# A change to a kernel

A Trainium2 kernel in Tile. Each change is traced through the code before it is run; then its result is given, and at the end why.

## The inputs

From the reference program:

~~~python
kernel_name = 'mk_perceiver_d4_seqx_r4_ac1f24'
~~~

The reference program's inputs, by name, type and shape:

~~~text
x: float32 [16, 64, 256]
ctx_768: float32 [16, 1024, 192]
mask_BxS2_bk0: bool [16, 1024]
L0_xattn_Wq: float32 [256, 256]
L0_xattn_Wk: float32 [256, 192]
L0_xattn_Wv: float32 [256, 192]
L0_xattn_Wo: float32 [256, 256]
L0_attn_ln_w: float32 [256]
L0_attn_ln_b: float32 [256]
L0_attn_in_proj_w: float32 [1288, 256]
L0_attn_conv_w: float32 [768, 4]
L0_attn_conv_b: float32 [768]
L0_attn_dt_bias: float32 [8]
L0_attn_A_log: float32 [8]
L0_attn_D: float32 [8]
L0_attn_norm_w: float32 [512]
L0_attn_out_proj_w: float32 [256, 512]
L0_ffn_gate_w: float32 [8, 256]
L0_ffn_up_w: float32 [8, 256, 256]
L0_ffn_up_b: float32 [8, 256]
L0_ffn_down_w: float32 [8, 256, 256]
L0_ffn_down_b: float32 [8, 256]
L0_ffn_sh_up_w: float32 [256, 256]
L0_ffn_sh_up_b: float32 [256]
L0_ffn_sh_down_w: float32 [256, 256]
L0_ffn_sh_down_b: float32 [256]
L1_xattn_Wq: float32 [256, 512]
L1_xattn_Wk: float32 [192, 512]
L1_xattn_Wv: float32 [192, 512]
L1_xattn_Wo: float32 [512, 256]
L1_xattn_bo: float32 [256]
L1_attn_norm_w: float32 [256]
L1_attn_in_proj_w: float32 [1024, 256]
L1_attn_in_proj_b: float32 [1024]
L1_attn_conv_w: float32 [512, 512, 4]
L1_attn_conv_b: float32 [512]
L1_attn_out_proj_w: float32 [256, 512]
L1_attn_out_proj_b: float32 [256]
L1_attn_A_log: float32 [512, 16]
L1_attn_D_param: float32 [512]
L1_attn_dt: float32 [512]
L1_attn_B_param: float32 [512, 16]
L1_attn_C_param: float32 [512, 16]
L1_ffn_gate_w: float32 [8, 256]
L1_ffn_w1: float32 [8, 256, 1024]
L1_ffn_b1: float32 [8, 1024]
L1_ffn_w2: float32 [8, 1024, 256]
L1_ffn_b2: float32 [8, 256]
L2_xattn_Wq: float32 [256, 512]
L2_xattn_Wk: float32 [192, 512]
L2_xattn_Wv: float32 [192, 512]
L2_xattn_Wo: float32 [512, 256]
L2_xattn_bo: float32 [256]
L2_attn_in_proj_w: float32 [1024, 256]
L2_attn_conv_w: float32 [512, 1, 4]
L2_attn_conv_b: float32 [512]
L2_attn_x_proj_w: float32 [48, 512]
L2_attn_dt_proj_w: float32 [512, 16]
L2_attn_dt_proj_b: float32 [512]
L2_attn_A_log: float32 [512, 16]
L2_attn_D: float32 [512]
L2_attn_norm_w: float32 [512]
L2_attn_out_proj_w: float32 [256, 512]
L2_ffn_gate_w: float32 [8, 256]
L2_ffn_correction_bias: float32 [8]
L2_ffn_Wg: float32 [8, 256, 128]
L2_ffn_Wu: float32 [8, 256, 128]
L2_ffn_Wd: float32 [8, 128, 256]
L2_ffn_Wg_s: float32 [256, 128]
L2_ffn_Wu_s: float32 [256, 128]
L2_ffn_Wd_s: float32 [128, 256]
L3_xattn_ln_x_g: float32 [192]
L3_xattn_ln_x_b: float32 [192]
L3_xattn_ln_l_g: float32 [256]
L3_xattn_ln_l_b: float32 [256]
L3_xattn_qn_g: float32 [64]
L3_xattn_kn_g: float32 [64]
L3_xattn_Wq: float32 [256, 256]
L3_xattn_Wkv: float32 [512, 192]
L3_xattn_Wlkv: float32 [512, 256]
L3_xattn_Wo: float32 [256, 256]
L3_xattn_bo: float32 [256]
L3_attn_Wq: float32 [256, 256]
L3_attn_Wk: float32 [256, 256]
L3_attn_Wv: float32 [256, 256]
L3_attn_Wo: float32 [256, 256]
L3_ffn_wg: float32 [256, 8]
L3_ffn_w1: float32 [8, 256, 1024]
L3_ffn_b1: float32 [8, 1024]
L3_ffn_w2: float32 [8, 1024, 256]
L3_ffn_b2: float32 [8, 256]
~~~

## The kernel

This version passes the check below. Parts that the changes do not touch are left out, as marked.

~~~python
from contextlib import ExitStack
import concourse.bass as bass
import concourse.tile as tile
from concourse import bass_utils, mybir
from concourse._compat import with_exitstack
from concourse.masks import make_identity
F32 = mybir.dt.float32
U8 = mybir.dt.uint8
AF = mybir.ActivationFunctionType
ALU = mybir.AluOpType
AX = mybir.AxisListType
PSUM = bass.MemoryType.PSUM
P = 128
B, TQ, D = 16, 64, 256
N = B * TQ
NT = N // P
S, C = 1024, 192
C1 = C - P
NKC = S // P
class Table:
    def __init__(self, *entries):
        self.at, self.n = {}, 0
# ... lines 23 to 41 left out
def bc(ap, axis, n):
    ap = ap.unsqueeze(axis)
    shape = list(ap.shape)
    shape[axis] = n
    return ap.to_broadcast(shape)
class Queue:
    def __init__(self, then, engine):
        self.then, self.engine = then, engine
# ... lines 50 to 55 left out
class Net:
    def __init__(self, ctx, tc, a):
# ... lines 58 to 61 left out
        self.resid = ctx.enter_context(tc.tile_pool(name="resid", bufs=1))
        self.wpool = ctx.enter_context(tc.tile_pool(name="w", bufs=5))
        self.small = ctx.enter_context(tc.tile_pool(name="small", bufs=2))
# ... lines 65 to 79 left out
        self.xnT = self.resid.tile([P, 2, N], F32, name="xnT")
# ... lines 81 to 115 left out
    def add_row(self, name, pool):
        lo, hi = ROWS.at[name]
        row = pool.tile([P, D], F32, name="row")
        self.nc.scalar.dma_start(out=row, in_=self.a["prow"][:, lo:hi].to_broadcast([P, D]))
        order = mybir.DependencyInfo(mybir.DependencyClass.NoSync, mybir.DependencyReason.DATA)
        for t in range(NT):
            ins = self.nc.gpsimd.tensor_tensor(self.X[:, t, :], self.X[:, t, :], row, ALU.add)
            self.tc.add_manual_dep(ins.ins, self.last_root.ins.name, order, reason="after the norm")
# ... lines 124 to 130 left out
    def in_order(self, ins, engine="pe"):
# ... lines 132 to 140 left out
    def mm(self, out, lhsT, rhs, start=True, stop=True):
        self.in_order(self.nc.tensor.matmul(out, lhsT=lhsT, rhs=rhs, start=start, stop=stop))
    def tr(self, out, in_):
        self.in_order(self.nc.tensor.transpose(out, in_, self.ident))
    def copy(self, i, out, in_):
        if i % 2 == 0:
            self.nc.vector.tensor_copy(out, in_)
        else:
            self.nc.scalar.copy(out, in_)
# ... lines 150 to 155 left out
    def layernorm(self, dst, src, eps=1e-5, twice=None, then=None):
        nc = self.nc
        st = self.small.tile([P, NT, 6], F32, tag="st", name="st")
# ... lines 159 to 203 left out
    def ctx_sigma(self, b, cx):
        nc = self.nc
        st = self.small.tile([P, NKC, 6], F32, tag="st", name="st")
# ... lines 207 to 214 left out
        nc.vector.tensor_reduce(nm, ps, AX.X, ALU.max, negate=True)
        nc.scalar.activation(out, ps, AF.Exp, bias=nm, accum_out=sm)
        nc.vector.reciprocal(sm, sm)
        nc.vector.tensor_scalar(out, out, sm, None, ALU.mult)
    def transpose_keys(self, dst, pr, pool):
        for jh in range(2):
            pt = pool.tile([P, 512], F32, tag="t", name="pst")
# ... lines 222 to 225 left out
    def xattn_direct(self, L):
        nc, tc, a = self.nc, self.tc, self.a
        dve, act = self.queue("dve", nc.vector), self.queue("act", nc.scalar)
        H = 16
        wq = self.w(a[f"{L}_Wq"].rearrange("(k p) n -> p k n", p=P), [P, 2, D], "wq")
        wk = self.w(a[f"{L}_Wk"].rearrange("(k p) n -> p k n", p=P), [P, 2, D], "wk")
        wv = self.w(a[f"{L}_Wv"].rearrange("(k p) n -> p k n", p=P), [P, 2, D], "wv")
        wo = self.w(a[f"{L}_Wo"].rearrange("(k p) n -> p k n", p=P), [P, 4, D], "wo")
        with ExitStack() as es:
            one = es.enter_context(tc.tile_pool(name=f"{L}one", bufs=1))
            two = es.enter_context(tc.tile_pool(name=f"{L}two", bufs=2))
            thr = es.enter_context(tc.tile_pool(name=f"{L}thr", bufs=3))
            ps_s = es.enter_context(tc.tile_pool(name=f"{L}ps_s", bufs=2, space=PSUM))
            ps_t = es.enter_context(tc.tile_pool(name=f"{L}ps_t", bufs=3, space=PSUM))
            ps_o = es.enter_context(tc.tile_pool(name=f"{L}ps_o", bufs=1, space=PSUM))
            own = one.tile([P, 2], F32, name="own")
# ... lines 242 to 245 left out
            vs = []
# ... lines 247 to 251 left out
            qb = one.tile([P, 2, B, 2, TQ], F32, name="qb")
            for g in range(2):
                for m in range(2):
# ... lines 255 to 259 left out
                    src = ps.rearrange("p (b q) -> p b q", q=TQ)
# ... lines 261 to 265 left out
            def project(b, piece):
# ... lines 267 to 271 left out
                if piece < 2:
# ... lines 273 to 275 left out
                    for n in range(2):
                        rows = slice(n * 64, (n + 1) * 64)
# ... lines 278 to 281 left out
                else:
# ... lines 283 to 288 left out
                    for i in range(2):
                        for n in range(2):
                            rows, jj = slice(n * 64, (n + 1) * 64), 2 * jh + i
# ... lines 292 to 303 left out
            def scores(b, c):
                pss = [ps_s.tile([P, S], F32, tag="s", name="pss") for _ in range(2)]
                m = c // 2
                for n in range(2):
                    cols = slice(n * 512, (n + 1) * 512)
                    for e in range(2):
                        r = ((2 * c + e) % 4) * 32
                        ql = qb[r : r + 32, m, b].rearrange("p h q -> p (h q)")
# ... lines 312 to 317 left out
            def exps(ps, nm):
                pr = thr.tile([P, S], F32, tag="pr", name="pr", bufs=4)
                sm = self.small.tile([P, 1], F32, tag="sm", name="sm", bufs=4)
                act.activation(pr, ps, AF.Exp, bias=nm, accum_out=sm)
                return pr, sm
# ... lines 323 to 325 left out
            def transposes(dst, pr):
                for jh, copy in enumerate((dve.tensor_copy, act.copy)):
                    pt = ps_t.tile([P, 512], F32, tag="t", name="pst")
# ... lines 329 to 357 left out
            pss = scores(0, 0)
# ... lines 359 to 362 left out
            for i, (b, c) in enumerate(steps):
# ... lines 364 to 366 left out
                if ahead:
                    pss = scores(*ahead)
                    nms[0] = least(pss[0])
                pT = thr.tile([P, NKC, 2, P], F32, tag="pT", name="pT")
# ... lines 371 to 394 left out
    def xattn_folded(self, L):
        nc, tc, a = self.nc, self.tc, self.a
        H, DK = 8, 64
        wq = self.w(a[f"{L}_Wq"].rearrange("(k p) n -> p k n", p=P), [P, 2, 512], "wq")
        wkT = self.w(a[f"{L}_WkT"].rearrange("(k p) n -> p k n", p=P), [P, 4, 2 * P], "wkT")
        wv = self.w(a[f"{L}_Wv"].rearrange("(k p) n -> p k n", p=P), [P, 2, 512], "wv")
# ... lines 401 to 403 left out
        with ExitStack() as es:
            one = es.enter_context(tc.tile_pool(name=f"{L}one", bufs=1))
            two = es.enter_context(tc.tile_pool(name=f"{L}two", bufs=2))
            thr = es.enter_context(tc.tile_pool(name=f"{L}thr", bufs=3))
            ps_s = es.enter_context(tc.tile_pool(name=f"{L}ps_s", bufs=2, space=PSUM))
            ps_t = es.enter_context(tc.tile_pool(name=f"{L}ps_t", bufs=2, space=PSUM))
# ... lines 410 to 413 left out
            def queries(g, m):
                tok = slice(g * T, (g + 1) * T)
                qT = qTs[m] = two.tile([P, T], F32, tag="qT", name="qT")
                ps = ps_t.tile([P, T], F32, tag="t", name="psq")
                for k in range(2):
                    self.mm(ps, wq[:, k, m * P : (m + 1) * P], self.xnT[:, k, tok], k == 0, k == 1)
                nc.scalar.mul(qT, ps, float(DK**-0.5))
            def fold(g, m):
# ... lines 422 to 424 left out
                pss = [ps_s.tile([P, 1024], F32, tag="s", name="psqw") for _ in range(2)]
# ... lines 426 to 448 left out
                pTs[b] = two.tile([P, NKC, 512], F32, tag="pT", name="pT")
            def scores(b, r):
# ... lines 451 to 455 left out
                ql = [qw[:, i, b % G, 2 * r : 2 * r + 2, :].rearrange("p h q -> p (h q)") for i in range(2)]
# ... lines 457 to 459 left out
                for n in range(2):
                    cols, rows = slice(n * 512, (n + 1) * 512), slice(n * 64, (n + 1) * 64)
                    self.mm(ps[:, cols], ql[1][rows], c1[rows, :], False, True)
                pr = thr.tile([P, S], F32, tag="pr", name="pr")
                self.softmax(pr, ps)
                return pr
            def values(b, r):
# ... lines 467 to 471 left out
                for j in (2 * r, 2 * r + 1):
                    rows = slice((j % 2) * 64, (j % 2 + 1) * 64)
# ... lines 474 to 505 left out
            pr = scores(0, 0)
            for i, (b, r) in enumerate(steps):
# ... lines 508 to 532 left out
                pr = nxt
# ... lines 534 to 538 left out
    def mamba2(self):
# ... lines 540 to 542 left out
        HD, NH, T = 64, 8, TQ
# ... lines 544 to 549 left out
        with ExitStack() as es:
# ... lines 551 to 555 left out
            upto, after = (one.tile([P, T], F32, name=n) for n in ("upto", "after"))
# ... lines 557 to 585 left out
            pss, accs = {}, {}
# ... lines 587 to 602 left out
            def taps(c):
                src = pss[c].rearrange("p (b t) -> p b t", t=T)
# ... lines 605 to 694 left out
            tile_ps = es.enter_context(tc.tile_pool(name=f"{L}ps", bufs=1, space=PSUM))
# ... lines 696 to 698 left out
            def scores(t):
                tok = slice(t * P, (t + 1) * P)
# ... lines 701 to 728 left out
            def transposed(t):
                pt = tile_ps.tile([P, 512], F32, tag="t", name="pt")
# ... lines 731 to 793 left out
    def mamba_conv(self):
# ... lines 795 to 802 left out
        with ExitStack() as es:
# ... lines 804 to 808 left out
            row = one.tile([P, D], F32, name="row")
# ... lines 810 to 878 left out
            def toeplitz(i, more):
                T = two.tile([P, TB, TQ], F32, tag="T", name="T", bufs=4)
# ... lines 881 to 927 left out
    def mamba1(self):
# ... lines 929 to 931 left out
        NS, G, TK, LAG = 16, 2, 512, 3
        NG = NS // G
# ... lines 934 to 937 left out
        with ExitStack() as es:
# ... lines 939 to 956 left out
            pss, accs = {}, {}
# ... lines 958 to 971 left out
            def taps(c):
                src = pss[c].rearrange("p (b t) -> p b t", t=TQ)
# ... lines 974 to 1008 left out
            for c in range(4):
# ... lines 1010 to 1012 left out
                ):
                    tc.add_manual_dep(ins.ins, self.last_root.ins.name, order, reason="after the norm")
            for dA in dAs:
                ins = nc.gpsimd.memset(dA, 0.0)
                tc.add_manual_dep(ins.ins, self.last_root.ins.name, order, reason="after the norm")
# ... lines 1018 to 1056 left out
            def decays(i):
                hf, g, c = units[i]
                src = dls[c][:, hf * TK : (hf + 1) * TK].rearrange("p (b s) -> p b s", s=TQ)[:, :, 1:]
# ... lines 1060 to 1091 left out
            for c in range(4):
# ... lines 1093 to 1095 left out
                for hf in range(2):
                    pt = mid.tile([P, 512], F32, tag="m", name="ptd")
# ... lines 1098 to 1109 left out
            thr = es.enter_context(tc.tile_pool(name=f"{L}thr", bufs=3))
# ... lines 1111 to 1134 left out
            def add(i, n):
                hf, g, c = units[i]
                tok = slice(hf * TK, (hf + 1) * TK)
# ... lines 1138 to 1145 left out
            def roots(hf):
                pf = ps_f.tile([P, 512], F32, tag="f", name="pf")
                for t in range(4):
                    tok = slice((4 * hf + t) * P, (4 * hf + t + 1) * P)
# ... lines 1150 to 1193 left out
    def xattn3(self):
# ... lines 1195 to 1197 left out
        H, KT = 4, NKC + 1
        KEYS = KT * P
# ... lines 1200 to 1203 left out
        with ExitStack() as es:
# ... lines 1205 to 1208 left out
            ps_s = es.enter_context(tc.tile_pool(name=f"{L}ps_s", bufs=1, space=PSUM))
            d_off = dram.tile([B, KEYS], F32, name="d_off")
            mask8 = two.tile([B, S], U8, tag="pr", name="mask8")
            nc.scalar.dma_start(out=mask8, in_=a["mask"])
            off = two.tile([B, S], F32, tag="pr", name="off")
# ... lines 1214 to 1243 left out
            qb = one.tile([P, 2, B, 2, TQ], F32, name="qb")
# ... lines 1245 to 1247 left out
            same = one.tile([P, P], F32, name="same")
            nc.gpsimd.memset(same, 0.0)
            for h in range(2):
                r = slice(h * 64, (h + 1) * 64)
# ... lines 1252 to 1254 left out
            for i in range(2):
                for lst, nm in ((kks, "kk"), (vvs, "vv")):
                    x = one.tile([P, KT, H, 64], F32, name=f"{nm}{i}")
                    nc.gpsimd.memset(x[64 - 64 * i : 128 - 64 * i, NKC], 0.0)
                    lst.append(x)
            ctxs, offs, kvl, st, late = {}, {}, {}, {}, []
            def square(x, n):
                sq = two.tile([P, 2 * H, 64], F32, tag="sq", name="sq")
                act.activation(sq[:, : n * H].rearrange("p (j h) d -> p j h d", j=n), x, AF.Square)
                return x, n, sq
            def roots(x, n, sq):
                rn = self.small.tile([P, 2 * H], F32, tag="rnk", name="rnk", bufs=6)
                r = rn[:, : n * H]
                dve.tensor_reduce(r, sq[:, : n * H], AX.X, ALU.add)
                nc.gpsimd.tensor_scalar(r, r, 1.0 / 64, 1e-16, ALU.mult, ALU.max)
                nc.gpsimd.tensor_tensor(r, r, self.mhalf[:, : n * H], ALU.pow)
                late.append((x, r.rearrange("p (j h) -> p j h", j=n)))
            def scale():
                x, r = late.pop(0)
                dve.tensor_tensor(x, x, bc(r, 3, 64), ALU.mult)
# ... lines 1275 to 1278 left out
            def latents(b):
                own = slice(b % 2 * 64, b % 2 * 64 + 64)
                if b % 2 == 0:
                    pl = mid.tile([P, 512], F32, tag="m", name="pkl")
                    for k in range(2):
                        self.mm(pl, self.xnT[:, k, b * TQ : b * TQ + P], wl[:, k, :], k == 0, k == 1)
                    kvl[0] = two.tile([P, 512], F32, tag="kvl", name="kvl")
                    act.copy(kvl[0], pl)
                for i, dst in enumerate((kks[b % 2], vvs[b % 2])):
                    nc.gpsimd.tensor_copy(
                        dst[own, NKC].rearrange("p h d -> p (h d)"), kvl[0][own, i * D : (i + 1) * D]
                    )
                return kks[b % 2][:, NKC : NKC + 1]
            def project(b, j):
# ... lines 1293 to 1298 left out
                for n in range(2):
                    r = slice(n * 64, (n + 1) * 64)
# ... lines 1301 to 1315 left out
            def keys_T(b):
                kk = kks[b % 2]
                st["kT"] = kT = one.tile([P, 2, KEYS], F32, tag="kT", name="kT")
                pts = [[mid.tile([P, 512], F32, tag="m", name="ptk") for _ in range(2)] for _ in range(2)]
                last = mid.tile([P, 512], F32, tag="m", name="ptl")
                def move(c, j):
                    pt, at = (last, c) if j == NKC else (pts[c][j // 4], j % 4)
                    self.tr(
                        pt[:, at * P : (at + 1) * P], kk[:, j, 2 * c : 2 * c + 2, :].rearrange("p h d -> p (h d)")
# ... lines 1325 to 1330 left out
                act.copy(kT[:, :, S:], last[:, : 2 * P].rearrange("p (c k) -> p c k", c=2))
                for c in range(2):
                    for j in (3, 7):
                        move(c, j)
                        j0 = j // 4 * 4
                        act.copy(kT[:, c, j0 * P : (j0 + 4) * P], pts[c][j // 4])
            def scores(b, c):
                if c == 0:
                    st["sums"] = self.small.tile([P, 2], F32, tag="sums", name="sums")
                ps = ps_s.tile([P, 3 * 512], F32, tag="s", name="pss")
                ql = qb[:, c, b].rearrange("p h q -> p (h q)")
                for n0 in range(0, KEYS, 512):
                    cols = slice(n0, min(n0 + 512, KEYS))
                    self.mm(ps[:, cols], ql, st["kT"][:, c, cols])
                pr = two.tile([P, KEYS], F32, tag="pr", name="pr")
                nm = self.small.tile([P, 1], F32, tag="nm", name="nm", bufs=4)
                dve.tensor_tensor_reduce(pr, ps[:, :KEYS], offs[b], 1.0, 3e38, ALU.add, ALU.min, nm)
                act.activation(pr, pr, AF.Exp, bias=nm, scale=-1.0, accum_out=st["sums"][:, c : c + 1])
                return pr
            def probs_T(c, pr):
                pT = two.tile([P, KT, P], F32, tag="pT", name="pT")
                for j0 in range(0, KT, 4):
                    pt = mid.tile([P, 512], F32, tag="m", name="ptp")
                    m = min(4, KT - j0)
                    for j in range(m):
                        self.tr(pt[:, j * P : (j + 1) * P], pr[:, (j0 + j) * P : (j0 + j + 1) * P])
                    src = pt[:, : m * P].rearrange("p (j q) -> p j q", q=P)
                    if c == 1 and j0 == 4:
                        dve.tensor_copy(pT[:, j0 : j0 + m], src)
                    else:
                        act.copy(pT[:, j0 : j0 + m], src)
                return pT
            def values(b, c, pT):
                if c == 0:
                    st["po"] = mid.tile([P, 512], F32, tag="m", name="po")
                for j in range(KT):
                    for h in range(2):
                        self.mm(
                            st["po"][h * 64 : (h + 1) * 64, c * TQ : (c + 1) * TQ],
                            vvs[b % 2][:, j, 2 * c + h, :],
                            pT[:, j, h * TQ : (h + 1) * TQ],
# ... lines 1372 to 1374 left out
            def diag():
                ri = self.small.tile([P, 2], F32, tag="ri2", name="ri2")
                dve.reciprocal(ri, st["sums"])
                rd = two.tile([P, 2, TQ], F32, tag="rd", name="rd")
                nc.gpsimd.tensor_tensor(rd, bc(eye2, 1, 2), bc(ri, 2, TQ), ALU.mult)
                return rd
            def spread(rd):
# ... lines 1382 to 1384 left out
                act.copy(rb, pb[:, :P].rearrange("p (c q) -> p c q", c=2))
# ... lines 1386 to 1395 left out
            q = self.xn.rearrange("p t (h d) -> p t h d", h=H)
            for i in range(4):
                ps = mid.tile([P, 512], F32, tag="m", name="psq")
                for t in range(2):
                    tt = 2 * i + t
                    for k in range(2):
                        self.mm(
                            ps[:, t * D : (t + 1) * D], self.xnT[:, k, tt * P : (tt + 1) * P], wq[:, k, :], k == 0, k == 1
                        )
                act.copy(q[:, 2 * i : 2 * i + 2], ps.rearrange("p (t h d) -> p t h d", t=2, h=H))
# ... lines 1406 to 1408 left out
            for i in range(4):
                scale()
                pt = mid.tile([P, 512], F32, tag="m", name="ptq")
                for c in range(2):
                    for t in range(2):
                        self.tr(
                            pt[:, (2 * c + t) * P : (2 * c + t + 1) * P],
                            q[:, 2 * i + t, 2 * c : 2 * c + 2, :].rearrange("p h d -> p (h d)"),
                        )
                src = pt.rearrange("p (c b q) -> p c b q", c=2, b=4)
                bs = slice(4 * i, 4 * i + 4)
                dve.tensor_scalar(qb[:64, :, bs, 0, :], src[:64], gain[:64], None, ALU.mult)
                act.mul(qb[64:, :, bs, 1, :], src[64:], gain[64:])
            scale()
            self.add_row(f"{L}_bo", one)
            for b in range(B):
# ... lines 1425 to 1456 left out
                dve.tensor_tensor(
                    oT[:, :, b * TQ : (b + 1) * TQ], st["po"][:, :P].rearrange("p (c q) -> p c q", c=2), rb, ALU.mult
                )
                if more:
                    scale()
            self.set_order(False)
            self.out_proj(oT, wo, mid)
    def attn3(self):
        nc, tc, a = self.nc, self.tc, self.a
        dve, act = self.queue("dve", nc.vector), self.queue("act", nc.scalar)
        L = "L3_attn"
        H, HD = 16, 16
        wqk = self.wpool.tile([P, 2, 2, D], F32, tag="w", name="wqk")
        for i, n in enumerate(("Wq", "Wk")):
            nc.gpsimd.dma_start(out=wqk[:, :, i, :], in_=a[f"{L}_{n}"].rearrange("(k p) n -> p k n", p=P))
        wv = self.w(a[f"{L}_Wv"].rearrange("(k p) n -> p k n", p=P), [P, 2, D], "wv")
        wo = self.w(a[f"{L}_Wo"].rearrange("(k p) n -> p k n", p=P), [P, 2, D], "wo")
        with ExitStack() as es:
            one = es.enter_context(tc.tile_pool(name=f"{L}one", bufs=1))
# ... lines 1476 to 1492 stand in the diff
            wm = one.tile([P, 4 * H], F32, name="wm")
            nc.vector.tensor_reduce(wm, w4, AX.X, ALU.add)
            nc.vector.tensor_scalar(wm, wm, 1.0 / HD, None, ALU.mult)
            nc.vector.tensor_tensor(w4, w4, bc(wm, 2, HD), ALU.subtract)
            self.norm_T(mid, "m")
            self.set_order(True)
            st = [{} for _ in range(NT)]
            def project(t):
                tok = slice(t * P, (t + 1) * P)
# ... lines 1502 to 1510 stand in the diff
                ps3 = ps.rearrange("p (h d) -> p h d", d=HD)
                aug = augs[t % 2]
# ... lines 1513 to 1519 stand in the diff
                for i in range(2):
                    pt = mid.tile([P, 4, P], F32, tag="m", name="pt")
                    for c in range(4):
                        h = i * H + 4 * c
                        self.tr(pt[:, c, :], augs[t % 2][:, h : h + 4, :].rearrange("p h d -> p (h d)"))
# ... lines 1525 to 1571 stand in the diff
                dve.tensor_tensor(on, o3[:, :, :HD], bc(ri, 2, HD), ALU.mult)
            def values_T(t):
                on = st[t].pop("on").rearrange("p h d -> p (h d)")
                pt = mid.tile([P, 512], F32, tag="m", name="pto")
                for c in range(2):
                    self.tr(pt[:, c * P : (c + 1) * P], on[:, c * P : (c + 1) * P])
                st[t]["po"] = pt
            def keep_T(t):
                oT = st[t]["oT"] = two.tile([P, 2, P], F32, tag="oT", name="oT")
                dve.tensor_copy(oT, st[t].pop("po")[:, : 2 * P].rearrange("p (c q) -> p c q", c=2))
            def output(t):
                oT = st[t].pop("oT")
                py = mid.tile([P, 512], F32, tag="m", name="py")
                for c in range(2):
                    self.mm(py[:, :D], oT[:, c, :], wo[:, c, :], c == 0, c == 1)
                dve.tensor_tensor(self.X[:, t, :], self.X[:, t, :], py[:, :D], ALU.add)
            project(0)
            keep(0)
# ... lines 1590 to 1596 stand in the diff
                if now:
# ... lines 1598 to 1614 stand in the diff
                    probs_T(i)
                if last:
                    output(i - 1)
                if i + 2 < NT:
                    keep(i + 2)
            self.set_order(False)
    def gate_logits(self, wg, pool, tag, dst):
        ps = pool.tile([P, 512], F32, tag=tag, name="pgate")
        for t in range(NT):
            for k in range(2):
                self.mm(ps[:, t * 8 : (t + 1) * 8], self.xnT[:, k, t * P : (t + 1) * P], wg[:, k, :], k == 0, k == 1)
        self.nc.vector.tensor_copy(dst, ps[:, : NT * 8].rearrange("p (t e) -> p t e", e=8))
    def softmax8(self, s):
        nc = self.nc
        m = self.small.tile([P, NT], F32, tag="g1", name="g1")
        nc.vector.tensor_reduce(m, s, AX.X, ALU.max)
        nc.vector.tensor_tensor(s, s, bc(m, 2, 8), ALU.subtract)
        nc.scalar.activation(s, s, AF.Exp)
        self.over_sum(s, s, 0.0)
    def over_sum(self, out, s, eps):
# ... lines 1635 to 1640 left out
        nc.vector.tensor_tensor(out, s, bc(m, 2, s.shape[2]), ALU.mult)
    def ranks(self, dst, s, n, pool):
# ... lines 1643 to 1645 left out
        other, own = bc(s, 2, n), bc(s, 3, n)
        nc.vector.tensor_tensor(gt, other, own, ALU.is_gt)
        nc.vector.tensor_tensor(eq, other, own, ALU.is_equal)
        nc.vector.tensor_tensor(eq, eq, bc(self.lt8[:, :n, :n], 1, NT), ALU.mult)
        nc.vector.tensor_tensor(gt, gt, eq, ALU.add)
        nc.vector.tensor_reduce(dst, gt, AX.X, ALU.add)
    def add_down_bias(self, comb, i, big, mid, pool, more=None):
# ... lines 1653 to 1659 left out
        for t in range(NT):
            tok = slice(t * P, (t + 1) * P)
            ps = mid.tile([P, 512], F32, tag="m", name="pb")
            self.mm(ps[:, :D], cT[:, tok], self.downb[:, i, :], True, more is None)
            if more is not None:
                more(ps[:, :D], tok)
            nc.vector.tensor_tensor(self.X[:, t, :], self.X[:, t, :], ps[:, :D], ALU.add)
    def experts(self, comb, hidden, act, w_up, w_down, b_up, big, mid, two):
        nc = self.nc
        HC = hidden // P
        for e in range(8):
            wu, wd = w_up(e), w_down(e)
            hT = two.tile([P, HC, N], F32, tag="hT", name="hT")
            for c in range(HC):
                ps = big.tile([P, N], F32, tag="b", name="pu")
                for n in range(2):
                    for k in range(2):
                        self.mm(
                            ps[:, n * 512 : (n + 1) * 512],
                            wu[:, k, c * P : (c + 1) * P],
                            self.xnT[:, k, n * 512 : (n + 1) * 512],
# ... lines 1681 to 1691 left out
    def moe_pools(self, es, L):
        tc = self.tc
        return (
            es.enter_context(tc.tile_pool(name=f"{L}one", bufs=1)),
            es.enter_context(tc.tile_pool(name=f"{L}two", bufs=2)),
            es.enter_context(tc.tile_pool(name=f"{L}big", bufs=2, space=PSUM)),
            es.enter_context(tc.tile_pool(name=f"{L}mid", bufs=4, space=PSUM)),
        )
    def choices(self, r, one, mid):
# ... lines 1701 to 1705 left out
        on = one.tile([P, 8, J], F32, name="on")
# ... lines 1707 to 1714 left out
        nc.vector.tensor_tensor(prev, upto, oh, ALU.subtract)
# ... lines 1716 to 1719 left out
    def slots(self, place, oh, s, one, mid, NG, keep):
# ... lines 1721 to 1729 left out
        if keep:
            nc.vector.tensor_reduce(t1, oh.rearrange("p e j -> p j e"), AX.X, ALU.add)
            nc.vector.tensor_scalar(t1, t1, 1.0, -65536.0, ALU.subtract, ALU.mult)
            nc.vector.tensor_tensor(sl, sl, t1, ALU.add)
        at = one.tile([P, J, NG + 1], F32, name="at")
        inb = one.tile([P, J, P], F32, name="inb")
        val = one.tile([P, J, 2, NG], F32, name="val")
        nc.vector.tensor_tensor(at, bc(sl, 2, NG + 1), bc(self.nth[:, : NG + 1], 1, J), ALU.is_ge)
        nc.vector.tensor_reduce(low, at[:, :, 1:], AX.X, ALU.add)
        nc.vector.scalar_tensor_tensor(low, low, -float(P), sl, ALU.mult, ALU.add)
        for h in range(4):
            js = slice(h * J // 4, (h + 1) * J // 4)
            nc.vector.tensor_tensor(inb[:, js], bc(low[:, js], 2, P), bc(lane, 1, J // 4), ALU.is_equal)
        nc.vector.tensor_tensor(at[:, :, :NG], at[:, :, :NG], at[:, :, 1:], ALU.subtract)
        nc.vector.tensor_tensor(val[:, :, 0], at[:, :, :NG], bc(self.token, 2, NG), ALU.mult)
        prod = one.tile([P, 8, J], F32, name="prod")
        for k in range(2):
            ks = slice(k * NT, (k + 1) * NT)
            nc.vector.tensor_tensor(prod[:, :, ks], oh[:, :, ks], s.rearrange("p t e -> p e t"), ALU.mult)
        nc.vector.tensor_reduce(gate, prod.rearrange("p e j -> p j e"), AX.X, ALU.add)
        nc.vector.tensor_tensor(val[:, :, 1], at[:, :, :NG], bc(gate, 2, NG), ALU.mult)
# ... lines 1751 to 1753 left out
        row, weight, none, second = (one.tile([P, NG], F32, name=f"row{i}") for i in range(4))
        src, to = (one.tile([P, NG], I32, name=f"at{i}") for i in range(2))
# ... lines 1756 to 1758 left out
        nc.vector.tensor_scalar(src, second, 0.0, None, ALU.max)
# ... lines 1760 to 1762 left out
        return src, to, weight
    def take(self, src, g, n, d_x, pool):
        xg = pool.tile([P, n, D], F32, tag="xg", name="xg", bufs=3)
        for i in range(n):
            self.nc.gpsimd.indirect_dma_start(
# ... lines 1768 to 1770 left out
                in_offset=bass.IndirectOffsetOnAxis(ap=src[:, g + i : g + i + 1], axis=0),
            )
        return xg
    def expert(self, xg, n, wu, wd, bias, act, weight, to, g, d_y, sent, big, mid, two):
        nc = self.nc
        W, HC = n * P, 8
        pt = mid.tile([P, 2, W], F32, tag="m", name="pxg")
        for i in range(n):
            for k in range(2):
                nc.tensor.transpose(pt[:, k, i * P : (i + 1) * P], xg[:, i, k * P : (k + 1) * P], self.ident)
        xT = two.tile([P, 2, W], F32, tag="xT", name="xT")
        nc.vector.tensor_copy(xT, pt)
        hT = two.tile([P, HC, W], F32, tag="hT", name="hT")
        per = N // W
# ... lines 1785 to 1809 left out
    def add_sent(self, d_y, sent, pool):
        nc = self.nc
        sync = mybir.DependencyInfo(mybir.DependencyClass.Sync, mybir.DependencyReason.DATA)
        for t in range(NT):
# ... lines 1814 to 1817 left out
            for other in sent:
                self.tc.add_manual_dep(ins.ins, other, sync, reason="sent rows")
# ... lines 1820 to 1822 left out
    def rows_dram(self, es, L):
        dram = es.enter_context(self.tc.tile_pool(name=f"{L}rows", bufs=1, space=bass.MemoryType.DRAM))
        return dram.tile([N, D], F32, name=f"{L}x"), dram.tile([2 * N, D], F32, name=f"{L}y")
    def ffn0(self):
# ... lines 1827 to 1831 left out
        with ExitStack() as es:
# ... lines 1833 to 1842 left out
            for c in range(2):
                ps = big.tile([P, N], F32, tag="b", name="pus")
                for n in range(2):
                    for k in range(2):
                        self.mm(
                            ps[:, n * 512 : (n + 1) * 512],
                            su[:, k, c * P : (c + 1) * P],
                            self.xnT[:, k, n * 512 : (n + 1) * 512],
# ... lines 1851 to 1854 left out
            def shared(ps, tok):
                for c in range(2):
                    self.mm(ps, hT[:, c, tok], sd[:, c, :], False, c == 1)
# ... lines 1858 to 1869 left out
    def ffn1(self):
        nc, a = self.nc, self.a
        L = "L1_ffn"
        NG = 2 * N // P + 7
        I32 = mybir.dt.int32
        wg = self.w(a[f"{L}_gate_wT"].rearrange("(k p) n -> p k n", p=P), [P, 2, 8], "wg")
        with ExitStack() as es:
# ... lines 1877 to 1892 left out
            nc.vector.tensor_tensor(over, bc(self.nth[:, : 2 * NT], 1, 8), bc(pn[:, :8], 2, 2 * NT), ALU.is_lt)
            nc.vector.tensor_reduce(fill, over, AX.X, ALU.add)
            nc.vector.tensor_scalar(fill, fill, float(P), None, ALU.mult)
            nc.vector.tensor_tensor(below, self.lt8, bc(fill, 1, 8), ALU.mult)
            nc.vector.tensor_reduce(base, below, AX.X, ALU.add)
            place = one.tile([P, 8, 2 * NT], F32, name="place")
            nc.vector.scalar_tensor_tensor(place, pq, -1.0, bc(base, 2, 2 * NT), ALU.add, ALU.add)
# ... lines 1900 to 1902 left out
            of = one.tile([P, NG], F32, name="of")
            whose = one.tile([P, NG], I32, name="whose")
            nc.vector.tensor_tensor(fill, fill, base, ALU.add)
            nc.vector.tensor_tensor(done, bc(fill, 1, NG), bc(self.nth[:, :NG], 2, 8), ALU.is_le)
# ... lines 1907 to 1909 left out
            src, to, weight = self.slots(place, oh, s, one, mid, NG, False)
            self.add_down_bias(s, 1, big, mid, one)
            sent = []
            for g in range(NG):
                up = two.tile([P, 2048 + 8], F32, tag="up", name="up", bufs=3)
                down = two.tile([P, 8, D], F32, tag="down", name="down", bufs=3)
                for t, name in ((up, "up"), (down.rearrange("p c d -> p (c d)"), "down")):
# ... lines 1917 to 1922 left out
                    if t is up:
                        xg = self.take(src, g, 1, d_x, two)
# ... lines 1925 to 1927 left out
    def ffn2(self):
        nc, a = self.nc, self.a
        L = "L2_ffn"
        NG, I = 4, P
        wg = self.w(a[f"{L}_gate_wT"].rearrange("(k p) n -> p k n", p=P), [P, 2, 8], "wg")
        with ExitStack() as es:
# ... lines 1934 to 1942 left out
            nc.vector.tensor_tensor(sc, s, bc(self.bcast(f"{L}_correction_bias"), 1, NT), ALU.add)
# ... lines 1944 to 1947 left out
            nc.vector.tensor_tensor(pair, pair, bc(gr, 3, 2), ALU.mult)
# ... lines 1949 to 1952 left out
            for e in range(-1, 8):
                src = [a[f"{L}_{k}_s"] if e < 0 else a[f"{L}_{k}"][e] for k in ("Wg", "Wu", "Wd")]
                wgu = self.wpool.tile([P, 2, 2, I], F32, tag="w", name="wgu")
                for i in range(2):
                    nc.gpsimd.dma_start(out=wgu[:, i], in_=src[i].rearrange("(k p) n -> p k n", p=P))
                wd = self.w(src[2], [I, D], "wd")
                pg, pu = (big.tile([P, N], F32, tag="b", name=n) for n in ("pg", "pu"))
                for i, ps in enumerate((pg, pu)):
                    for n in range(2):
                        cols = slice(n * 512, (n + 1) * 512)
                        for k in range(2):
                            self.mm(ps[:, cols], wgu[:, i, k, :], self.xnT[:, k, cols], k == 0, k == 1)
# ... lines 1965 to 1975 left out
    def ffn3(self):
# ... lines 1977 to 1980 left out
        with ExitStack() as es:
# ... lines 1982 to 1985 left out
            nc.scalar.dma_start(out=d_y.rearrange("(i p) d -> p i d", p=P), in_=bc(zero, 1, 2 * NT))
# ... lines 1987 to 1998 left out
            nc.vector.tensor_tensor(place, pq, bc(base, 2, 2 * NT), ALU.add)
# ... lines 2000 to 2002 left out
            src, to, weight = self.slots(place, oh, s, one, mid, 16, True)
# ... lines 2004 to 2008 left out
            for e in range(8):
                wu = self.w(a[f"{L}_w1"][e].rearrange("(k p) n -> p k n", p=P), [P, 2, 1024], "wu")
                wd = self.w(a[f"{L}_w2"][e].rearrange("(k p) n -> p k n", p=P), [P, 8, D], "wd")
                xg = self.take(src, 2 * e, 2, d_x, two)
# ... lines 2013 to 2015 left out
def layouts(i):
    import numpy as np
    def pad_heads(w):
        out = np.zeros((16, 32, w.shape[1]), w.dtype)
        out[:, :16] = w.reshape(16, 16, -1)
        return out.reshape(512, -1)
    d = {}
    d["x"] = i["x"].reshape(N, D)
# ... lines 2024 to 2027 left out
    d["ctxP"] = i["ctx_768"].reshape(B, NKC, P, C).transpose(0, 2, 1, 3)
# ... lines 2029 to 2047 left out
        d[f"{L}_{k}_wT"] = i[f"{L}_{k}_w"].T
    d["L0_ffn_gate_wT"] = i["L0_ffn_gate_w"].T
    for k in ("up_w", "down_w", "sh_up_w", "sh_down_w"):
        d[f"L0_ffn_{k}"] = i[f"L0_ffn_{k}"]
    d["L1_ffn_gate_wT"] = i["L1_ffn_gate_w"].T
    def by_expert(w):
        return w.reshape(8, -1, P, w.shape[-1]).transpose(0, 2, 1, 3).reshape(8 * P, -1)
    d["L1_ffn_up"] = np.concatenate([by_expert(i["L1_ffn_w1"]), by_expert(i["L1_ffn_b1"].reshape(8, -1, 1))], 1)
    d["L1_ffn_down"] = by_expert(i["L1_ffn_w2"])
    d["L2_ffn_gate_wT"] = i["L2_ffn_gate_w"].T
    for k in ("Wg", "Wu", "Wd", "Wg_s", "Wu_s", "Wd_s"):
        d[f"L2_ffn_{k}"] = i[f"L2_ffn_{k}"]
    d["L3_xattn_WkvT"] = twice(i["L3_xattn_Wkv"].T)
    for k in ("Wq", "Wlkv", "Wo"):
        d[f"L3_xattn_{k}T"] = i[f"L3_xattn_{k}"].T
# ... lines 2063 to 2068 stand in the diff
    shared = np.stack([i["L0_ffn_sh_down_b"], np.zeros(D, np.float32), np.zeros(D, np.float32)])[None]
    d["downb"] = np.concatenate([np.stack([i["L0_ffn_down_b"], i["L1_ffn_b2"], i["L3_ffn_b2"]], 1), shared])
    def column(name):
        v = i[name]
        if name in ("L3_xattn_qn_g", "L3_xattn_kn_g"):
            v = np.concatenate([v, v])
        if name.startswith("L3_xattn_ln_x"):
            v = np.concatenate([v, v[P:]])
        if name.endswith("conv_w"):
            v = v.reshape(-1, 4)
        if name in ("L0_ffn_up_b", "L3_ffn_b1"):
            v = v.reshape(-1)
        v = v.reshape(v.shape[0] // P, P, -1)
        return v.transpose(1, 0, 2).reshape(P, -1)
    d["pcol"] = np.concatenate([column(n) for n in COLS.at], 1)
# ... lines 2084 to 2121 left out
def kernel(**inputs):
# ... lines 2123 to 2126 left out
    return r.results[0]["out"].reshape(B, TQ, D)
~~~

## The check

Each version is built for the chip and then run in the instruction-level simulator with its race detector on. The run must end, and the outputs must be finite and agree with the reference within bounds. A version can fail by a data race, a semaphore race, a deadlock, NaN or inf, wrong values, a read of memory that it has not written, or a refusal by the build. The simulator fills memory that was never written with NaN and refuses most reads of bytes that still belong to an earlier tile. Tile gives a tile its slot at its first write; tiles of one tag take their slots in the order in which the code first writes them, while other ready work may be reordered; a deadlock over slots is found when the kernel is built.

## Change 1, to the kernel above

~~~diff
--- before.py
+++ after.py
@@ -1476,17 +1476,13 @@
             two = es.enter_context(tc.tile_pool(name=f"{L}two", bufs=2))
             mid = es.enter_context(tc.tile_pool(name=f"{L}mid", bufs=6, space=PSUM))
             ps_s = es.enter_context(tc.tile_pool(name=f"{L}ps_s", bufs=1, space=PSUM))
-            own = one.tile([P, 4], F32, name="own")
-            nc.gpsimd.memset(own, 0.0)
-            for h in range(4):
-                nc.gpsimd.memset(own[32 * h : 32 * h + 32, h : h + 1], 1.0 / HD)
             augs, vs = [], []
             for i in range(2):
                 aug = one.tile([P, 2 * H, 32], F32, name=f"aug{i}")
                 nc.gpsimd.memset(aug, 0.0)
                 augs.append(aug)
             for i in range(4):
-                v = one.tile([P, H, HD + 1], F32, name=f"v{i}")
+                v = one.tile([P, 2, H // 2, HD + 1], F32, name=f"v{i}")
                 nc.gpsimd.memset(v, 1.0)
                 vs.append(v)
             w4 = wqk.rearrange("p k i (h d) -> p (k i h) d", d=HD)
@@ -1502,9 +1498,15 @@
                 ps = mid.tile([P, 512], F32, tag="m", name="pqk")
                 for k in range(2):
                     self.mm(ps, self.xnT[:, k, tok], wqk[:, k], k == 0, k == 1)
-                pv = mid.tile([P, 512], F32, tag="m", name="pv")
-                for k in range(2):
-                    self.mm(pv[:, :D], self.xnT[:, k, tok], wv[:, k, :], k == 0, k == 1)
+                pv = mid.tile([P, 2, P], F32, tag="m", name="pv")
+                for b in range(2):
+                    keys = slice(t * P + b * TQ, t * P + (b + 1) * TQ)
+                    for k in range(2):
+                        for hh in range(2):
+                            r = slice(hh * 64, (hh + 1) * 64)
+                            self.mm(
+                                pv[r, b, :], self.xnT[:, k, keys], wv[:, k, hh * P : (hh + 1) * P], k == 0, k == 1
+                            )
                 st[t]["p"] = ps, pv
             def keep(t):
                 ps, pv = st[t].pop("p")
@@ -1513,7 +1515,7 @@
                 sq = two.tile([P, 2 * H, HD], F32, tag="sq", name="sq")
                 act.activation(sq, ps3, AF.Square, scale=float((HD - 1) ** -0.5))
                 act.copy(aug[:, :, :HD], ps3)
-                act.copy(vs[t % 4][:, :, :HD], pv[:, :D].rearrange("p (h d) -> p h d", d=HD))
+                act.copy(vs[t % 4][:, :, :, :HD], pv.rearrange("p b (g d) -> p b g d", d=HD))
                 dve.tensor_reduce(aug[:, :, HD], sq, AX.X, ALU.add)
             def channels(t):
                 pts = []
@@ -1525,47 +1527,44 @@
                     pts.append(pt)
                 st[t]["t"] = pts
             def keys(t):
-                st[t]["ka"] = two.tile([P, 4, P], F32, tag="ka", name="ka")
-                act.copy(st[t]["ka"], st[t]["t"][1])
-            def queries(t):
-                qb = st[t]["qb"] = two.tile([P, 4, 2, 4, TQ], F32, tag="qb", name="qb")
-                src = st[t].pop("t")[0].rearrange("p c (b q) -> p c b q", q=TQ)
-                for h in range(2):
-                    act.mul(qb[:, :, :, h, :], src, own[:, h : h + 1])
-                for h in range(2, 4):
-                    dve.tensor_scalar(qb[:, :, :, h, :], src, own[:, h : h + 1], None, ALU.mult)
+                pts = st[t].pop("t")
+                ka = st[t]["ka"] = two.tile([P, 4, P], F32, tag="ka", name="ka")
+                qa = st[t]["qa"] = two.tile([P, 4, P], F32, tag="qa", name="qa")
+                act.copy(ka, pts[1])
+                act.mul(qa, pts[0], 1.0 / HD)
             def scores(t):
-                qb, ka = st[t].pop("qb"), st[t].pop("ka")
-                ps = ps_s.tile([P, 8, 2, TQ], F32, tag="s", name="pss")
-                for g in range(8):
-                    c, h = divmod(2 * g, 4)
+                qa, ka = st[t].pop("qa"), st[t].pop("ka")
+                ps = ps_s.tile([P, H, TQ], F32, tag="s", name="pss")
+                for h in range(H):
+                    c, j = divmod(h, 4)
+                    rows = slice(32 * j, 32 * j + 32)
                     for b in range(2):
-                        ql = qb[:, c, b, h : h + 2, :].rearrange("p h q -> p (h q)")
-                        self.mm(ps[:, g, b, :], ql, ka[:, c, b * TQ : (b + 1) * TQ])
-                pr = st[t]["pr"] = two.tile([P, 8, 2, TQ], F32, tag="pr", name="pr")
-                mx = two.tile([P, 8, 2], F32, tag="mx", name="mx")
+                        r = slice(b * 64, (b + 1) * 64)
+                        self.mm(ps[r, h, :], qa[rows, c, r], ka[rows, c, r])
+                pr = st[t]["pr"] = two.tile([P, H, TQ], F32, tag="pr", name="pr")
+                mx = two.tile([P, H], F32, tag="mx", name="mx")
                 dve.tensor_reduce(mx, ps, AX.X, ALU.max)
-                dve.tensor_tensor(pr, ps, bc(mx, 3, TQ), ALU.subtract)
+                dve.tensor_tensor(pr, ps, bc(mx, 2, TQ), ALU.subtract)
             def exps(t):
                 act.activation(st[t]["pr"], st[t]["pr"], AF.Exp)
             def probs_T(t):
                 pr = st[t].pop("pr")
-                pT = st[t]["pT"] = two.tile([P, 8, 2, TQ], F32, tag="pT", name="pT")
+                pT = st[t]["pT"] = two.tile([P, 8, P], F32, tag="pT", name="pT")
                 for i, copy in enumerate((act.copy, dve.tensor_copy)):
-                    pt = mid.tile([P, 4, 2, TQ], F32, tag="m", name="ptp")
+                    pt = mid.tile([P, 4, P], F32, tag="m", name="ptp")
                     for g in range(4):
-                        self.tr(
-                            pt[:, g].rearrange("p h q -> p (h q)"), pr[:, 4 * i + g].rearrange("p b k -> p (b k)")
-                        )
+                        h = 2 * (4 * i + g)
+                        self.tr(pt[:, g], pr[:, h : h + 2, :].rearrange("p h k -> p (h k)"))
                     copy(pT[:, 4 * i : 4 * i + 4], pt)
             def values(t):
                 pT, v = st[t].pop("pT"), vs[t % 4]
                 o = mid.tile([P, 512], F32, tag="m", name="o")
                 o3 = o[:, : H * (HD + 1)].rearrange("p (h d) -> p h d", h=H)
-                for h in range(H):
+                for g in range(8):
                     for b in range(2):
-                        r = slice(b * 64, (b + 1) * 64)
-                        self.mm(o3[r, h, :], pT[r, h // 2, h % 2, :], v[r, h, :])
+                        for hh in range(2):
+                            r, q = slice(hh * 64, (hh + 1) * 64), slice(b * 64, (b + 1) * 64)
+                            self.mm(o3[q, 2 * g + hh, :], pT[r, g, q], v[r, b, g, :])
                 ri = two.tile([P, H], F32, tag="ri", name="ri")
                 dve.reciprocal(ri, o3[:, :, HD])
                 on = st[t]["on"] = two.tile([P, H, HD], F32, tag="on", name="on")
@@ -1590,7 +1589,6 @@
             project(1)
             channels(0)
             keys(0)
-            queries(0)
             keep(1)
             for i in range(NT + 1):
                 now, after, last = i < NT, i + 1 < NT, i > 0
@@ -1598,17 +1596,15 @@
                     scores(i)
                 if last:
                     values(i - 1)
+                if now:
+                    exps(i)
                 if after:
                     channels(i + 1)
                     keys(i + 1)
-                if now:
-                    exps(i)
                 if last:
                     values_T(i - 1)
                 if i + 2 < NT:
                     project(i + 2)
-                if after:
-                    queries(i + 1)
                 if last:
                     keep_T(i - 1)
                 if now:
@@ -2063,6 +2059,7 @@
     d["mask"] = i["mask_BxS2_bk0"]
     for k in ("Wq", "Wk", "Wv"):
         d[f"L3_attn_{k}"] = i[f"L3_attn_{k}"]
+    d["L3_attn_Wv"] = i["L3_attn_Wv"].reshape(256, 8, 2, 16).transpose(0, 2, 1, 3).reshape(256, 256)
     d["L3_attn_Wo"] = i["L3_attn_Wo"]
     for k in ("wg", "w1", "w2"):
         d[f"L3_ffn_{k}"] = i[f"L3_ffn_{k}"]
~~~

### Trace

1. Hunks in order.
- Setup: `own` and its five GpSimd memsets go; `v{i}` becomes [128, 2, 8, 17], still memset to 1.0.
- `project`: `pv` becomes [128, 2, 128] fp32 (tag "m"), written by eight matmuls on 64-partition halves.
- `keep`: the copy into `vs` follows the new shape.
- `keys`/`queries`: `qb` goes; `qa` [128, 4, 128] is `pts[0]` times 1/16 on ScalarE.
- `scores`: `ps` becomes [128, 16, 64] in `ps_s`; 32 matmuls with 32-row operands; `pr`, `mx` reshaped.
- `probs_T`: transposes two heads at a time into `pT` [128, 8, 128].
- `values`: 32 matmuls into `o3`, operand rows `hh * 64`, output rows `b * 64`.
- Schedule: `queries` calls go; `exps(i)` moves ahead of `channels(i + 1)`.
- `layouts`: columns of `L3_attn_Wv` are permuted.

2. Wv layout. `reshape(256, 8, 2, 16).transpose(0, 2, 1, 3)` turns column (g, hh, d) into (hh, g, d). The original head is 2g + hh, so `wv[:, k, hh * P : (hh + 1) * P]` holds heads hh, 2 + hh, ..., 14 + hh. In `values` the head is `2 * g + hh` with `v[r, b, g, :]`. The indices agree.

3. Accumulation in `pv`. The tile is 256 fp32 = 1024 bytes a partition, one bank. Order for b = 0: (k0, hh0) start on partitions 0-63; (k0, hh1) start on partitions 64-127; then (k1, hh0) and (k1, hh1) accumulate. Does the second start clear the first group's bits? The Trainium skill, "PSUM — Partial Sum Buffer", states that a first matmul clears the bits over the bank only on the quadrants it writes, and that groups in different quadrants are independent. hh0 uses quadrants 0-1 and hh1 uses quadrants 2-3. For b = 1 the starts clear bits after both b = 0 groups have ended, and data stay. All operands span partitions 0-127, so only column tiles differ. `act.copy` then reads all 256 columns, each written, and column 16 of `v` keeps its 1.0 from the memset.

4. `keys`. `pts[0]` holds heads 0-15 of q, `pts[1]` those of k. After `self.tr`, partition 32j + d of chunk c is head 4c + j, channel d. `qa` and `ka` are written whole by ScalarE from PSUM, a legal source, before `scores` pops them. The old factor `1.0 / HD` from `own` survives in `act.mul(qa, pts[0], 1.0 / HD)`. Both `pts` tiles are now released by ScalarE reads within `keys`. The removed memsets ordered only the readers of `own`, which are gone as well.

5. Banks of `ps` in `scores`. A head is 64 fp32 = 256 bytes, so a 2048-byte bank holds 8 heads: h = 0-7 in the first bank, h = 8-15 in the second. The tile is 4096 bytes, two banks as before; with six for `mid` the total is 8.

6. The `scores` loop by hand: `self.mm(ps[r, h, :], qa[rows, c, r], ka[rows, c, r])`.
- h = 0, b = 0: operands on partitions 0-31, output partitions 0-63, bank 0, bytes 0-255.
- h = 0, b = 1: operands on 0-31, output 64-127, bank 0.
- h = 1, b = 0: operands on 32-63, output 0-63, bank 0, bytes 256-511.
- h = 2: operands on 64-95, bank 0. h = 3: operands on 96-127, bank 0.
- h = 8 (middle): c = 2, j = 0, operands on 0-31, bank 1.
- h = 15 (last): c = 3, j = 3, operands on 96-127, bank 1, bytes 1792-2047.
Values: contraction over one head's 32 channels, queries and keys of batch b; every element of `ps` is written once with start and stop set. Start partitions 0/32/64/96 are legal tile positions, and the printed `scores` of `xattn_direct` slices `qb[r : r + 32, ...]` over the same four offsets.

7. Are two row tiles writing one bank and quadrant unordered? The Trainium skill, "TensorE: Matmul & The Clock Gate", states that the row tile comes from the operands' start partition and that matmuls in distinct row groups run concurrently, a few nanoseconds apart in start. h = 0, b = 0 is tile (0, 0) and h = 1, b = 0 is tile (32, 0); both write bank 0, quadrants 0-1, with only the (0, 64) matmul between them. Adjacent pairs such as (h0, b1) and (h1, b0) lie in different quadrants, but the pair two apart shares both. Tile gives these two TensorE instructions queue order only, which does not suffice across row tiles of one tiling mode into one bank and quadrant. The body of `in_order` is left out; no printed line puts a semaphore between these matmuls. By contrast, `xattn_direct` takes `pss` as two tiles, and the old `scores` used full 128-row operands. The Trainium skill, "PSUM — Partial Sum Buffer", states that different row tiles cannot access one bank at once, that software has to synchronise them, and that such writes raise the collision error at four or more fp32 columns. These write 64. This is a PSUM bank conflict, first met in `scores(0)`.

8. `values`. `o3` is 16 × 17 × 4 = 1088 bytes in one bank. g = 0, b = 0: hh = 0 takes operands on partitions 0-63 and writes `o3[0:64, 0]`; hh = 1 takes operands on 64-127 and writes `o3[0:64, 1]`. These are adjacent instructions, from row tiles 0 and 64, into the same bank and quadrants 0-1. The old line used one `r` for operands and output, so the two row tiles wrote disjoint quadrants; the new line splits `r` from `q` and loses that. The last trip, g = 7, b = 1, repeats it on partitions 64-127. A second conflict of the same kind, 17 columns wide, arises in `values(0)`.

9. `probs_T`. `pr[:, h : h + 2, :]` is [128 (b, q), 128 (hh, k)]; transposed it is partitions (hh, k), columns (b, q), so `pT[r, g, q]` matches `v[r, b, g, :]` in keys and batch. `mx` [128, 16] with `bc(mx, 2, TQ)` fits `ps`.

10. Schedule and slots. `exps(i)` still follows `scores(i)` and precedes `probs_T(i)`. Tags "qa" and "ka" have two slots; tile i + 1 is written after `scores(i)` has read tile i. Tag "m" sees the same order of first writes, with `pts[0]` freed earlier. SBUF shrinks: `qb` at 8 KiB a slot gives way to `qa` at 2 KiB. No slot cycle appears.

11. Weighing. Indices, shapes, accumulation and space hold. Two faults remain, both TensorE writes from different row tiles into one bank and quadrant under queue order only: `scores(0)` (step 7) comes first in issue order, and `values(0)` (step 8) follows with back-to-back instructions. Neither depends on how other engines are scheduled. The forecast is a failure as a data race of the PSUM bank-conflict kind, most likely reported at `self.mm(ps[r, h, :], ...)`.

Verdict before the run: it fails with a data race (chance of passing: 13 in 100).

### Result

The version failed with a data race.

~~~text
PsumBankConflict: PSUM bank conflict (core 0): PE WRITE(pss_21271) and the earlier PE WRITE(pss_21271) both use PSUM bank 6, partitions 0-31, and nothing orders them: the earlier instruction is PE instruction #10858 and engine PE is only synchronized with PE instructions through #10857. PSUM collision: two Tensor Engine matmuls from different row tiles (stationary operands at SBUF partitions 0 and 32, tiling mode 32x64) write the same PSUM bank quadrant (partitions 0-63 and 0-63) without ordering. The PE array runs different row tiles of one tiling mode concurrently; on trn2 this is NRT error 1004 (PSUM_COLLISION) at 4 or more fp32 columns per matmul and silently wrong sums at 1-2 columns.
Prior Instruction I-21272 :  PE Matmult wait:S[Activation_49]>=1650 out=[dt.float32@pss_21271_set:[[1024, 64], [1, 64]]] in=[dt.float32@ka_21262_set:[[512, 32], [1, 64]], dt.float32@qa_21263_set:[[512, 32], [1, 64]]] start_tensor_calc=True stop_tensor_calc=True tile_size=(32, 64) tile_position=(0, 0) 
Current Instruction I-21274 :  PE Matmult out=[dt.float32@pss_21271_set+64:[[1024, 64], [1, 64]]] in=[dt.float32@ka_21262_set+16384:[[512, 32], [1, 64]], dt.float32@qa_21263_set+16384:[[512, 32], [1, 64]]] start_tensor_calc=True stop_tensor_calc=True tile_size=(32, 64) tile_position=(32, 0) 
~~~

## Trying a fix

Step 7 found it: `pss_21271`, bank 6, row tiles at partitions 0 and 32, I-21272 and I-21274. Each row tile needs its own bank or a completed reader between. Step 8's row tiles 0 and 64 in `values` need separate tiles too; both are mended.

~~~diff
--- before.py
+++ after.py
@@ -1476,5 +1476,5 @@
             two = es.enter_context(tc.tile_pool(name=f"{L}two", bufs=2))
             mid = es.enter_context(tc.tile_pool(name=f"{L}mid", bufs=6, space=PSUM))
-            ps_s = es.enter_context(tc.tile_pool(name=f"{L}ps_s", bufs=1, space=PSUM))
+            ps_s = es.enter_context(tc.tile_pool(name=f"{L}ps_s", bufs=2, space=PSUM))
             augs, vs = [], []
             for i in range(2):
@@ -1535,15 +1535,16 @@
             def scores(t):
                 qa, ka = st[t].pop("qa"), st[t].pop("ka")
-                ps = ps_s.tile([P, H, TQ], F32, tag="s", name="pss")
-                for h in range(H):
-                    c, j = divmod(h, 4)
+                pr = st[t]["pr"] = two.tile([P, H, TQ], F32, tag="pr", name="pr")
+                pr4 = pr.rearrange("p (c j) k -> p c j k", j=4)
+                mx = two.tile([P, 4, 4], F32, tag="mx", name="mx")
+                for j in range(4):
                     rows = slice(32 * j, 32 * j + 32)
-                    for b in range(2):
-                        r = slice(b * 64, (b + 1) * 64)
-                        self.mm(ps[r, h, :], qa[rows, c, r], ka[rows, c, r])
-                pr = st[t]["pr"] = two.tile([P, H, TQ], F32, tag="pr", name="pr")
-                mx = two.tile([P, H], F32, tag="mx", name="mx")
-                dve.tensor_reduce(mx, ps, AX.X, ALU.max)
-                dve.tensor_tensor(pr, ps, bc(mx, 2, TQ), ALU.subtract)
+                    ps = ps_s.tile([P, 4, TQ], F32, tag="s", name="pss")
+                    for c in range(4):
+                        for b in range(2):
+                            r = slice(b * 64, (b + 1) * 64)
+                            self.mm(ps[r, c, :], qa[rows, c, r], ka[rows, c, r])
+                    dve.tensor_reduce(mx[:, j, :], ps, AX.X, ALU.max)
+                    dve.tensor_tensor(pr4[:, :, j, :], ps, bc(mx[:, j, :], 2, TQ), ALU.subtract)
             def exps(t):
                 act.activation(st[t]["pr"], st[t]["pr"], AF.Exp)
@@ -1559,15 +1560,17 @@
             def values(t):
                 pT, v = st[t].pop("pT"), vs[t % 4]
-                o = mid.tile([P, 512], F32, tag="m", name="o")
-                o3 = o[:, : H * (HD + 1)].rearrange("p (h d) -> p h d", h=H)
+                os = [mid.tile([P, 512], F32, tag="m", name="o") for _ in range(2)]
+                o3 = [o[:, : 8 * (HD + 1)].rearrange("p (g d) -> p g d", g=8) for o in os]
                 for g in range(8):
                     for b in range(2):
                         for hh in range(2):
                             r, q = slice(hh * 64, (hh + 1) * 64), slice(b * 64, (b + 1) * 64)
-                            self.mm(o3[q, 2 * g + hh, :], pT[r, g, q], v[r, b, g, :])
-                ri = two.tile([P, H], F32, tag="ri", name="ri")
-                dve.reciprocal(ri, o3[:, :, HD])
+                            self.mm(o3[hh][q, g, :], pT[r, g, q], v[r, b, g, :])
+                ri = two.tile([P, 2, 8], F32, tag="ri", name="ri")
                 on = st[t]["on"] = two.tile([P, H, HD], F32, tag="on", name="on")
-                dve.tensor_tensor(on, o3[:, :, :HD], bc(ri, 2, HD), ALU.mult)
+                on4 = on.rearrange("p (g e) d -> p g e d", e=2)
+                for hh in range(2):
+                    dve.reciprocal(ri[:, hh, :], o3[hh][:, :, HD])
+                    dve.tensor_tensor(on4[:, :, hh, :], o3[hh][:, :, :HD], bc(ri[:, hh, :], 2, HD), ALU.mult)
             def values_T(t):
                 on = st[t].pop("on").rearrange("p h d -> p (h d)")
~~~

Each score tile now takes one row tile in one bank; its slot returns only after VectorE has read it, which orders the next row tile. `values` gives each `hh` its own bank. PSUM stays at 2 + 6 = 8 banks. `values` takes one more "m" slot, but both are read at once, so program order leaves no slot cycle. The strided `pr4` and `on4` views and a third, hidden fault are the remaining risks, judged small. Chance of passing: 86 in 100.

The patched version passed the check.

The run confirms that the patched program builds, ends, raises no race and gives right values; it was not run on a chip. The patch cures the score conflict: the reported pair, row tiles 0 and 32, now writes two different banks, and a slot's next row tile waits for VectorE's reads. The need for an own bank or a completed reader was put too strictly: disjoint quadrants of one bank, or a wait on the earlier matmuls, would also do, and the same holds for `values`. It gives up the single two-bank score tile: row tile 64 cannot start until VectorE has read that of 0, nor row tile 96 until it has read that of 32. The `values` hunk was not tested alone, so its need rests on the rule and not on a run.

## Why change 1 failed

The deciding rule is in the Trainium skill, "PSUM — Partial Sum Buffer": different row tiles of one tiling mode may not write the same quadrant of one bank at once, and software must synchronise them. Before the change, `scores` used one row tile throughout, and `values` gave its two row tiles disjoint quadrants.

A chip would be harmed too: the score writes are 64 fp32 columns wide, and the page gives error 1004 from 4 columns.

The trace in hindsight. Step 7 decided it, and it holds. It rested on the left-out body of `in_order`; the message settles that doubt. Steps 2 and 3 are borne out by the right values of the patched version, and so is the transposed layout of step 9, which the patch kept. The `values` conflict of step 8 was never reported: the first run stopped at `scores`, and the patched version had already mended it.

To carry over. When a change slices matmul operands to fewer than 128 partitions, list each matmul's operand start partition, output bank and output quadrants. Matmuls from different row tiles of one tiling mode that share a bank and quadrant must be moved to different banks or disjoint quadrants, or have a wait or an explicit drain between them.
